# Start-up ordering of the key path for the first two heads in the attention block (ScalarE prologue, GpSimd rotary product, shared unrotated-key buffer)

A Trainium2 kernel in raw Bass, reviewed for correctness before it was run.

## The reference

~~~python
import numpy as np
import jax
import jax.numpy as jnp
def _softmax(x, axis=-1):
    return jax.nn.softmax(x, axis=axis)
def _gelu(x):
    return jax.nn.gelu(x, approximate=True)
def _silu(x):
    return jax.nn.silu(x)
def _sigmoid(x):
    return jax.nn.sigmoid(x)
def _layernorm(x, axis=-1, eps=1e-05):
    m = jnp.mean(x, axis=axis, keepdims=True)
    v = jnp.var(x, axis=axis, keepdims=True)
    return (x - m) / jnp.sqrt(v + eps)
def _scatter_add(tgt, idx, src, axis=0):
    return tgt.at[idx].add(src)
def _segment_sum(src, seg, n):
    return jax.ops.segment_sum(src, seg, n)
kernel_name = 'mk_seq_postln_d1_jaxref_r8_8416f4'
def setup_inputs(seed: int=0):
    np.random.seed(seed)
    _w = jnp.asarray
    def _L0_attn_setup():
        import jax, jax.numpy as jnp
        import numpy as np
        INFTY_APPROX = 1e+30
        ROTARY_BASE = 10000.0
        D_HEAD = 128
        def rope(x, base=ROTARY_BASE):
            *_, length, width = x.shape
            half = width // 2
            positions = jnp.arange(length)[:, None].astype(jnp.float32)
            ang_freqs = jnp.power(base, -jnp.arange(half) / half)[None, :]
            radians = positions * ang_freqs
            cos = jnp.cos(radians).astype(x.dtype)[None, None]
            sin = jnp.sin(radians).astype(x.dtype)[None, None]
            even, odd = jnp.split(x, 2, axis=-1)
            return jnp.concatenate([even * cos - odd * sin, even * sin + odd * cos], axis=-1)
        key = jax.random.key(seed)
        ks = jax.random.split(key, 5)
        B, T, M, H, D = (2, 256, 128, 8, D_HEAD)
        x = jax.random.normal(ks[0], (B, T, M), dtype=jnp.float32)
        scale = M ** (-0.5)
        wq = jax.random.normal(ks[1], (M, H, D), dtype=jnp.float32) * scale
        wk = jax.random.normal(ks[2], (M, H, D), dtype=jnp.float32) * scale
        wv = jax.random.normal(ks[3], (M, H, D), dtype=jnp.float32) * scale
        wo = jax.random.normal(ks[4], (H, D, M), dtype=jnp.float32) * scale
        return {'x': x, 'wq': wq, 'wk': wk, 'wv': wv, 'wo': wo}
    _L0_attn_in = _L0_attn_setup()
    def _L0_ffn_setup():
        import jax, jax.numpy as jnp
        import numpy as np
        EPS = 1e-12
        def rms_norm(t, gamma):
            n = jnp.maximum(jnp.linalg.norm(t, axis=-1, keepdims=True), EPS)
            scale = jnp.sqrt(jnp.asarray(t.shape[-1], t.dtype))
            return t / n * scale * gamma
        key = jax.random.key(seed)
        ks = jax.random.split(key, 4)
        b, s, d = (4, 512, 128)
        e, t = (8, 64)
        hidden = 4 * d
        return {'x': jax.random.normal(ks[0], (b, s, d), dtype=jnp.float32), 'gamma_x': jnp.ones((d,), dtype=jnp.float32), 'gamma_slot': jnp.ones((d,), dtype=jnp.float32), 'slot_embeds': jax.random.normal(ks[1], (e, t, d), dtype=jnp.float32), 'w1': jax.random.normal(ks[2], (d, hidden), dtype=jnp.float32) * (1.0 / np.sqrt(d)), 'w2': jax.random.normal(ks[3], (hidden, d), dtype=jnp.float32) * (1.0 / np.sqrt(hidden))}
    _L0_ffn_in = _L0_ffn_setup()
    _d = {'L0_attn_x': _L0_attn_in['x'], 'L0_attn_wq': _L0_attn_in['wq'], 'L0_attn_wk': _L0_attn_in['wk'], 'L0_attn_wv': _L0_attn_in['wv'], 'L0_attn_wo': _L0_attn_in['wo'], 'L0_ffn_gamma_x': _L0_ffn_in['gamma_x'], 'L0_ffn_gamma_slot': _L0_ffn_in['gamma_slot'], 'L0_ffn_slot_embeds': _L0_ffn_in['slot_embeds'], 'L0_ffn_w1': _L0_ffn_in['w1'], 'L0_ffn_w2': _L0_ffn_in['w2']}
    _x0 = _d['L0_attn_x']
    _d['L0_attn_x'] = jax.random.normal(jax.random.fold_in(jax.random.key(seed), 1), (8, 1024, 128), dtype=_x0.dtype)
    del _x0
    return _d
def reference(L0_attn_x, L0_attn_wq, L0_attn_wk, L0_attn_wv, L0_attn_wo, L0_ffn_gamma_x, L0_ffn_gamma_slot, L0_ffn_slot_embeds, L0_ffn_w1, L0_ffn_w2):
    def _L0_attn_ref(x, wq, wk, wv, wo):
        import jax, jax.numpy as jnp
        import numpy as np
        INFTY_APPROX = 1e+30
        ROTARY_BASE = 10000.0
        D_HEAD = 128
        def rope(x, base=ROTARY_BASE):
            *_, length, width = x.shape
            half = width // 2
            positions = jnp.arange(length)[:, None].astype(jnp.float32)
            ang_freqs = jnp.power(base, -jnp.arange(half) / half)[None, :]
            radians = positions * ang_freqs
            cos = jnp.cos(radians).astype(x.dtype)[None, None]
            sin = jnp.sin(radians).astype(x.dtype)[None, None]
            even, odd = jnp.split(x, 2, axis=-1)
            return jnp.concatenate([even * cos - odd * sin, even * sin + odd * cos], axis=-1)
        B, T, M = x.shape
        q = jnp.einsum('bim,mhd->bhid', x, wq)
        k = jnp.einsum('bim,mhd->bhid', x, wk)
        v = jnp.einsum('bim,mhd->bhid', x, wv)
        q = rope(q)
        k = rope(k)
        s = jnp.einsum('bhid,bhjd->bhij', q, k) / jnp.asarray(D_HEAD, q.dtype)
        i = jnp.arange(T)[:, None]
        j = jnp.arange(T)[None, :]
        mask = (i < j)[None, None]
        s = s - jnp.asarray(INFTY_APPROX, s.dtype) * mask
        p = jax.nn.softmax(s, axis=-1)
        o = jnp.einsum('bhij,bhjd->bhid', p, v)
        return jnp.einsum('bhid,hdm->bim', o, wo)
    def _L0_ffn_ref(x, gamma_x, gamma_slot, slot_embeds, w1, w2):
        import jax, jax.numpy as jnp
        import numpy as np
        EPS = 1e-12
        def rms_norm(t, gamma):
            n = jnp.maximum(jnp.linalg.norm(t, axis=-1, keepdims=True), EPS)
            scale = jnp.sqrt(jnp.asarray(t.shape[-1], t.dtype))
            return t / n * scale * gamma
        b, s, d = x.shape
        e, t, _ = slot_embeds.shape
        xn = rms_norm(x, gamma_x)
        se = rms_norm(slot_embeds, gamma_slot)
        logits = jnp.einsum('bsd,etd->bset', xn, se)
        dispatch = jax.nn.softmax(logits, axis=1)
        slots = jnp.einsum('bsd,bset->betd', xn, dispatch)
        h = jax.nn.gelu(slots @ w1, approximate=False)
        processed = h @ w2
        combine = jax.nn.softmax(logits.reshape(b, s, e * t), axis=-1)
        out = jnp.einsum('bnd,bsn->bsd', processed.reshape(b, e * t, d), combine)
        return out
    x = L0_attn_x
    x = _layernorm(x + _L0_attn_ref(x, L0_attn_wq, L0_attn_wk, L0_attn_wv, L0_attn_wo), axis=-1)
    x = _layernorm(x + _L0_ffn_ref(x, L0_ffn_gamma_x, L0_ffn_gamma_slot, L0_ffn_slot_embeds, L0_ffn_w1, L0_ffn_w2), axis=-1)
    return x
_drawn_inputs = setup_inputs
def setup_inputs(seed=0):
    import zlib
    import numpy as np
    out = dict(_drawn_inputs(seed))
    spreads = {'L0_ffn_gamma_x': (1.0, 0.2), 'L0_ffn_gamma_slot': (1.0, 0.2)}
    factors = {}
    for name, (base, spread) in spreads.items():
        noise = np.random.default_rng([zlib.crc32(name.encode()), seed]).standard_normal(out[name].shape)
        drawn = base * np.exp(spread * noise) if base else spread * noise
        out[name] = jnp.asarray(drawn.astype(out[name].dtype))
    for name, factor in factors.items():
        out[name] = (out[name] * factor).astype(out[name].dtype)
    return out
~~~

## The kernel before

This version failed with a data race:

~~~text
RaceCondition: Single-core race (core 0)
WRITE(unrot_k) without proper synchronization with prior op READ(unrot_k) which is Pool instruction #11, but this WRITE is only synchronized with Pool instructions through #9.
Prior Instruction I-987 :  PL TensorTensor wait:S[raw_made_k]>=1 out=[dt.float32@rot_k_set:[[1024, 128], [1, 1024]]] in=[dt.float32@unrot_k_set:[[1024, 128], [1, 1024]], dt.float32@rope_set:[[2048, 128], [1, 1024]]] op=AluOpType.mult  update:S[cos_made_k]++1
Current Instruction I-2368 : ACT Activation wait:S[sin_made_k]>=1 out=[dt.float32@unrot_k_set:[[1024, 128], [1, 1024]]] in=[dt.float32@ps_turn_set:[[1024, 128], [1, 1024]], 0, 1, 0] func=ActivationFunctionType.Copy  update:S[raw_made_k]++1
~~~

Parts that the change does not touch are left out, as marked.

~~~python
from contextlib import ExitStack
import numpy as np
import concourse.bass as bass
from concourse import mybir
P = 128
BANK = 512
ALU = mybir.AluOpType
ACT = mybir.ActivationFunctionType
AX = mybir.AxisListType
F32 = mybir.dt.float32
F32R = mybir.dt.float32r
BF16 = mybir.dt.bfloat16
ROTARY_BASE = 10000.0
MASKED = -1e30
LN_EPS = 1e-5
UNSEEN = 3e38
WQ_HI, WQ_LO, WK_HI, WK_LO = range(4)
class Scope:
    def __init__(self, nc, ctx):
        self.nc, self.ctx = nc, ctx
    def sb(self, name, shape, dt):
        return self.ctx.enter_context(self.nc.sbuf_tensor(name, shape, dt))
    def ps(self, name, shape):
        return self.ctx.enter_context(self.nc.psum_tensor(name, shape, F32))
    def sem(self, name):
        return self.ctx.enter_context(self.nc.semaphore(name))
# ... lines 27 to 32 left out
class Kept:
    def __init__(self, s, H, T, N, F):
        NT, D = T // P, P
# ... lines 36 to 90 left out
TILES = (7, 6, 5, 4, 3, 2, 1, 0)
WIDTH = {t: P * (t + 1) for t in TILES}
PROBS_AT = {t: sum(WIDTH[u] for u in TILES if u > t) for t in TILES}
SLOT_FILLS = {"v": (0, 1), "s32": (1, 1), "k": (2, -1), "q": (3, -1), "s4": (4, 0), "s7": (5, 0),
              "s6": (6, 0), "s5": (7, 0), "s10": (8, 0)}
SLOT_OFFSET = {"s4": 192}
SLOT_TILES = {"s7": (7,), "s6": (6,), "s5": (5,), "s4": (4,), "s32": (3, 2), "s10": (1, 0)}
NB_SLOT = len(SLOT_FILLS)
TURN_FILLS = {"5b": (0, 1, (5, 4, 6)), "4a": (1, 1, (4, 0, 4)), "7a": (2, 1, (7, 0, 4)), "2": (3, 1, (2, 0, 3)),
              "5a": (4, 1, (5, 0, 4)), "3": (5, 1, (3, 0, 4)), "10": (6, 1, (1, 0, 2), (0, 0, 1)),
              "4b": (6, 0, (4, 4, 5)), "7b": (7, 0, (7, 4, 8)), "6b": (8, 0, (6, 4, 7)), "6a": (9, 0, (6, 0, 4))}
NB_TURN = 10
TURNS_OF_NO_HEAD = 6
TURN_AT = {"4b": 3 * P}
X_STEP = 2
FIRST_HEADS = 2
# ... lines 107 to 122 left out
def attention_block(nc, x, x_cols, wq, wk, wv, wo, rope_c, rope_s, gamma_x, gamma_slot, slots, w1, kept, y_t, inv_rows):
    B, T, M = x.shape
    H = wq.shape[1]
    NT = T // P
    D = P
    heads = B * H
    assert NT == 8 and H == 8 and B % 2 == 0
    with ExitStack() as ctx:
# ... lines 131 to 167 left out
        raw_made = [s.sem(f"raw_made_{n}") for n in "qk"]
        cos_made = [s.sem(f"cos_made_{n}") for n in "qk"]
        swap_landed = [s.sem(f"swap_landed_{n}") for n in "qk"]
        sin_made = [s.sem(f"sin_made_{n}") for n in "qk"]
# ... lines 172 to 186 left out
        NC = slots.shape[0] * slots.shape[1] // P
# ... lines 188 to 240 left out
        def _(sp):
# ... lines 242 to 272 left out
            def step(head):
# ... lines 274 to 281 left out
                if is_step(head, heads - 3):
                    sp.dma_start(kept.y_in, y_t[0, :, :]).then_inc(ahead_landed, 16)
                if is_step(head, heads - 2):
                    last = head.step(1).made()
                    sp.wait_ge(swap_landed[0], (last - 1) * 32)
                    sp.dma_start(kept.x_row, x[0, :, :].rearrange("(t p) m -> p t m", p=P)).then_inc(ahead_landed, 16)
                    sp.wait_ge(swap_landed[1], (last - 1) * 32)
                    sp.wait_ge(cos_made[1], last)
                    sp.dma_start(kept.se_raw, slots.rearrange("e t d -> (e t) d").rearrange("(c p) d -> p c d", p=P))\
                      .then_inc(se_landed, 16)
                    sp.dma_start(kept.w1_raw, w1).then_inc(small_landed, 16)
                    sp.dma_start(kept.gammas[:, 0:1], gamma_x.rearrange("(p a) -> p a", a=1)).then_inc(small_landed, 16)
                    sp.dma_start(kept.gammas[:, 1:2], gamma_slot.rearrange("(p a) -> p a", a=1)).then_inc(small_landed, 16)
            for half in range(2):
                sp.dma_start(kept.x_raw[:, half_cols(half)], x_cols[0, :, half_cols(half)])\
                  .then_inc(first_x_landed[half], 16)
            for i, table in enumerate((rope_c, rope_s)):
                sp.dma_start(kept.rope[:, i, :], table).then_inc(rope_landed[i], 16)
            steps(sp, step, 16)
        @block.gpsimd
        def _(pool):
            pool.memset(kept.minus_half[:, :], -0.5).then_inc(consts, 1)
            pool.memset(ident[:, :], 0.0).then_inc(consts, 1)
            pool.memset(causal[:, :], 0.0).then_inc(consts, 1)
            pool.wait_ge(consts, 3)
            pool.affine_select(out=ident[:, :], in_=ident[:, :], compare_op=ALU.not_equal, fill=1.0,
                               base=0, pattern=[[-1, P]], channel_multiplier=1).then_inc(consts, 1)
            pool.affine_select(out=causal[:, T - P:T], in_=causal[:, T - P:T], compare_op=ALU.is_ge, fill=MASKED,
                               base=0, pattern=[[-1, P]], channel_multiplier=1).then_inc(consts, 1)
            def mul_cos_k(head):
                if not head.live():
                    return
                if head.step(-1).live():
                    pool.wait_ge(lo_made[1], head.step(-1).made())
                pool.wait_ge(raw_made[1], head.made())
                pool.tensor_tensor(rot[1][:, :], unrot[1][:, :], kept.rope[:, 0, :], ALU.mult).then_inc(cos_made[1], 1)
            def mul_sin(which, head):
                if not head.live():
                    return
                pool.wait_ge(swap_landed[which], head.number() * 32)
                pool.tensor_tensor(swapped[which][:, :], swapped[which][:, :], kept.rope[:, 1, :],
                                   ALU.mult).then_inc(sin_made[which], 1)
            def rotate_add(which, head):
                if not head.live():
                    return
                pool.wait_ge(cos_made[which], head.made() * (2 - which))
                pool.wait_ge(sin_made[which], head.made())
                pool.tensor_tensor(rot[which][:, :], rot[which][:, :], swapped[which][:, :],
                                   ALU.add).then_inc(rotated[which], 1)
            def split_lo(which, head):
                if not head.live():
                    return
                pool.wait_ge(hi_made[which], head.made())
                out = qk[head.par][which]
                pool.tensor_tensor(out[:, 1, :], rot[which][:, :], f32(out[:, 0, :]), ALU.subtract)\
                    .then_inc(lo_made[which], 1)
            def add_y(head):
                if not head.live():
                    return
                if head.no == 0:
                    if head.step(-1).live():
                        pool.wait_ge(y_stored, head.batch() * 16)
                    for g in range(2):
                        pool.wait_ge(y_scaled[g], head.made())
                    pool.tensor_scalar(y_sum[:, :], y_head[:, :], 1.0, 1.0, ALU.mult, ALU.mult).then_inc(y_added, 1)
                else:
                    pool.wait_ge(y_added, head.step(-1).made())
                    for g in range(2):
                        pool.wait_ge(y_scaled[g], head.made())
                    pool.tensor_tensor(y_sum[:, :], y_sum[:, :], y_head[:, :], ALU.add).then_inc(y_added, 1)
            def step(head):
                before, after = head.step(-1), head.step(1)
                mul_cos_k(after)
                mul_sin(1, after)
                rotate_add(1, after)
                mul_sin(0, after)
                rotate_add(0, after)
                split_lo(1, after)
                split_lo(0, after)
                if is_step(head, heads - 1):
                    norm_ahead()
                if not is_step(head, heads):
                    add_y(before)
            def norm_ahead():
                done = [0]
                def step(ins):
                    done[0] += 1
                    ins.then_inc(norm_step, 1)
                    pool.wait_ge(norm_step, done[0])
                pool.memset(kept.z_row_first[:, :, P:P + 1], 1.0).then_inc(ones_made, 1)
                pool.wait_ge(stats_b, 1)
                kept.first_norm(pool, step, slice(0, NT)).then_inc(normed, 1)
                pool.wait_ge(normed, 1)
                pool.wait_ge(se_squared, NC)
                rms = kept.rms[:, 0:NC]
                step(pool.tensor_scalar(rms, kept.stats[:, 1, 0:NC, 0], 1e-24, 1.0, ALU.max, ALU.mult))
                step(pool.tensor_tensor(rms, rms, kept.minus_half[:, 0:NC], ALU.pow))
                for c in range(NC):
                    last = pool.tensor_scalar(kept.se_row[:, c, :], kept.se_raw[:, c, :], kept.rms[:, c:c + 1],
                                              float(P) ** 0.5, ALU.mult, ALU.mult)
                last.then_inc(se_norm, 1)
            pool.sem_inc(raw_made[0], 2)
            first = Head(0, 0, heads)
            pool.wait_ge(rope_landed[0], 16)
            mul_cos_k(first)
            pool.wait_ge(rope_landed[1], 16)
            pool.wait_ge(lo_made[0], 1)
            steps(pool, step, 16)
        @block.scalar
        def _(act):
            def exp(name, head, i=0):
                if not head.live():
                    return
                t = SLOT_TILES[name][i]
                act.wait_ge(maxed[t], head.made())
                act.activation(probs_tile(t), score_tile(name, head, i), ACT.Exp, scale=-1.0,
                               bias=neg_max[:, head.par, t:t + 1],
                               accum_out=sums[:, head.par, t:t + 1]).then_inc(exped[t], 1)
            def raw_k(head):
                if not head.live():
                    return
                act.wait_ge(filled["k"], head.made())
                if head.step(-1).live():
                    act.wait_ge(sin_made[1], head.step(-1).made())
                act.activation(unrot[1][:, :], slot("k", head), ACT.Copy).then_inc(raw_made[1], 1)
            def raw_q(head):
                if not head.live():
                    return
                if head.step(-1).live():
                    act.wait_ge(sin_made[0], head.step(-1).made())
                act.wait_ge(filled["q"], head.made() * 2)
                for place, half in enumerate((0, 1)):
                    if place == 1:
                        act.wait_ge(cos_made[0], head.made() * 2 - 1)
                    act.activation(unrot[0][:, half_cols(half)], slot("q", head)[:, half_cols(half)],
                                   ACT.Copy).then_inc(raw_made[0], 1)
            def split_hi(which, head):
                if not head.live():
                    return
                act.wait_ge(rotated[which], head.made())
                act.activation(qk[head.par][which][:, 0, :], rot[which][:, :], ACT.Copy).then_inc(hi_made[which], 1)
            def split_v_hi(head):
                if not head.live(-2, -2):
                    return
                _, _, v_pair, tiles = v_of(head)
                act.wait_ge(filled["v"], head.made() + 2)
                act.activation(v_pair[:, 0, tiles, :, :], v_sums(head).rearrange("p (t i d) -> p t i d", t=4, i=2),
                               ACT.Copy).then_inc(v_hi, 1)
            def turn(name, head, weighed=None):
                if not head.live():
                    return
                if weighed is not None and head.step(-1).live():
                    act.wait_ge(weighed, head.step(-1).made())
                act.wait_ge(turned, head.turns(name))
                for hi, src in turn_views(name, head, 0):
                    last = act.activation(hi, src, ACT.Copy)
                last.then_inc(turn_hi, 1)
            def turn_shared(before, head):
                act.wait_ge(turned, head.turns("4b"))
                if before.live():
                    act.wait_ge(high_done, before.made())
                    for hi, src in turn_views("10", before, 0):
                        last = act.activation(hi, src, ACT.Copy)
                if head.live():
                    for hi, src in turn_views("4b", head, 0):
                        last = act.activation(hi, src, ACT.Copy)
                last.then_inc(turn_hi, 1)
            def split_x_hi(head, half):
                act.wait_ge(x_landed, head.batch() * 16 + 16)
                act.activation(x_half(head, half, 0), kept.x_raw[:, half_cols(half)], ACT.Copy).then_inc(x_hi, 1)
            def split_rest_hi(n, part, scale):
                act.wait_ge(rest_landed, 32)
                act.activation(kept.w[:, FIRST_HEADS:H, part, :],
                               rest_raw[n][:, 0:(H - FIRST_HEADS) * D].rearrange("p (h d) -> p h d", d=D),
                               ACT.Copy, scale=scale).then_inc(rest_hi, 1)
            for n, w in (("k", wk), ("q", wq)):
                act.dma_start(w_first[n], w[:, 0:FIRST_HEADS, :].rearrange("m h d -> m (h d)"))\
                   .then_inc(w_landed[n], 16)
            for n, w in (("k", wk), ("q", wq)):
                act.dma_start(w_raw[n][:, 0:D // 2], w[:, 0, D // 2:D]).then_inc(crossed_landed, 16)
            act.wait_ge(consts, 1)
            act.activation(inv[:, 0, :], kept.minus_half[:, :], ACT.Exp)
            for half in range(2):
                act.wait_ge(first_x_landed[half], 16)
                act.activation(kept.x_t[0][:, 0, half_cols(half)], kept.x_raw[:, half_cols(half)], ACT.Copy)\
                   .then_inc(first_x_hi, 1)
            act.dma_start(w_raw["v"], wv.rearrange("d h m -> d (h m)")).then_inc(w_landed["v"], 16)
            act.dma_start(w_raw["o"].rearrange("p (h m) -> p h m", h=H), wo.rearrange("h d m -> d h m"))\
               .then_inc(w_landed["o"], 16)
            first, second = Head(0, 0, heads), Head(0, 1, heads)
            for n, w in (("k", wk), ("q", wq)):
                act.dma_start(rest_raw[n][:, 0:(H - FIRST_HEADS) * D], w[:, FIRST_HEADS:H, :].rearrange("m h d -> m (h d)"))\
                   .then_inc(rest_landed, 16)
            act.wait_ge(crossed_landed, 32)
            for which, n, scale in ((1, "k", 1.0), (0, "q", 1.0 / P)):
                act.wait_ge(w_landed[n], 16)
                act.activation(crossed[which][0], w_crossed[n], ACT.Copy, scale=scale).then_inc(crossed_hi, 1)
            raw_k(first)
            split_rest_hi("k", WK_HI, 1.0)
            split_rest_hi("q", WQ_HI, 1.0 / P)
            raw_k(second)
            split_hi(1, first)
            split_hi(0, first)
            act.wait_ge(wvo_made, 1)
            act.activation(wvo_part(0), slot("k", first), ACT.Copy).then_inc(wvo_hi, 1)
            def step(head):
                before, after = head.step(-1), head.step(1)
                if before.live():
                    split_v_hi(before)
                if not is_step(head, 0):
                    split_hi(0, head)
                turn("4a", before)
                turn("7a", before)
                exp("s32", before, 1)
                exp("s32", before, 0)
                if not is_step(head, 0):
                    raw_k(after)
                    raw_q(after)
                turn("2", before, low_done)
                turn("5a", before)
                exp("s4", head)
                if is_step(head, 0):
                    raw_q(after)
                    exp("s7", head)
                    split_v_hi(head.step(-2))
                turn("3", before)
                turn_shared(before, head)
                if is_step(head, heads):
                    act.wait_ge(z_turned, 1)
                    act.activation(kept.z_t[:, 0, :], z_slot, ACT.Copy).then_inc(z_hi, 1)
                if not is_step(head, 0):
                    exp("s7", head)
                for half in range(2):
                    if loads_x(head, half):
                        split_x_hi(head, half)
                exp("s6", head)
                split_hi(1, after)
                turn("7b", head)
                turn("6b", head)
                exp("s5", head)
                if is_step(head, 0):
                    split_v_hi(before)
                exp("s10", head, 1)
                exp("s10", head, 0)
                turn("6a", head, split_done)
                turn("5b", head)
            steps(act, step, 16)
        @block.vector
        def _(dve):
            def rowmax(name, head, i=0):
                if not head.live():
                    return
                t = SLOT_TILES[name][i]
                dve.wait_ge(filled[name], head.made())
                tile = score_tile(name, head, i)
                dve.tensor_tensor_reduce(tile, tile, causal[:, T - WIDTH[t]:T], -1.0, UNSEEN, ALU.add, ALU.min,
                                         neg_max[:, head.par, t:t + 1]).then_inc(maxed[t], 1)
            def invert(head):
                if not head.live():
                    return
                for t in TILES:
                    dve.wait_ge(exped[t], head.made())
                dve.reciprocal(inv[:, head.par, :], sums[:, head.par, :]).then_inc(inverted, 1)
            def mul_cos_q(head):
                if not head.live():
                    return
                if head.step(-1).live():
                    dve.wait_ge(lo_made[0], head.step(-1).made())
                dve.wait_ge(filled["q"], head.made() * 2 - 1)
                for place, half in enumerate((1, 0)):
                    if place == 1:
                        dve.wait_ge(raw_made[0], head.made() * 2 - 1)
                    dve.tensor_tensor(rot[0][:, half_cols(half)], slot("q", head)[:, half_cols(half)],
                                      kept.rope[:, 0, half_cols(half)], ALU.mult).then_inc(cos_made[0], 1)
            def turn(name, head):
                if not head.live():
                    return
                dve.wait_ge(turn_hi, head.turns(name))
                for (hi, src), (lo, _) in zip(turn_views(name, head, 0), turn_views(name, head, 1)):
                    last = dve.tensor_tensor(lo, src, f32(hi), ALU.subtract)
                last.then_inc(turn_lo, 1)
            def turn_shared(before, head):
                dve.wait_ge(turn_hi, head.turns("4b"))
                if before.live():
                    for (hi, src), (lo, _) in zip(turn_views("10", before, 0), turn_views("10", before, 1)):
                        last = dve.tensor_tensor(lo, src, f32(hi), ALU.subtract)
                if head.live():
                    for (hi, src), (lo, _) in zip(turn_views("4b", head, 0), turn_views("4b", head, 1)):
                        last = dve.tensor_tensor(lo, src, f32(hi), ALU.subtract)
                last.then_inc(turn_lo, 1)
            def split_v_lo(head):
                if not head.live(-2, -2):
                    return
                _, _, v_pair, tiles = v_of(head)
                dve.wait_ge(v_hi, head.made() + 2)
                dve.tensor_tensor(v_pair[:, 1, tiles, :, :], v_sums(head).rearrange("p (t i d) -> p t i d", t=4, i=2),
                                  f32(v_pair[:, 0, tiles, :, :]), ALU.subtract).then_inc(v_lo, 1)
            def scale_y(g, head):
                if not head.live():
                    return
                dve.wait_ge((low_done, split_done)[g], head.made())
                dve.wait_ge(inv_landed, head.made() * 16)
                if head.step(-1).live():
                    dve.wait_ge(y_added, head.step(-1).made())
                tiles = slice(4 * g, 4 * g + 4)
                dve.tensor_tensor(y_head[:, g * BANK:(g + 1) * BANK].rearrange("d (p t) -> d p t", t=4),
                                  ps_y[:, g, :].rearrange("d (t p) -> d p t", p=P),
                                  inv_b[:, :].rearrange("d (p t) -> d p t", t=NT)[:, :, tiles],
                                  ALU.mult).then_inc(y_scaled[g], 1)
            def split_x_lo(head, half):
                dve.wait_ge(x_hi, head.batch() * 2 + (half + 1))
                dve.tensor_tensor(x_half(head, half, 1), kept.x_raw[:, half_cols(half)], f32(x_half(head, half, 0)),
                                  ALU.subtract).then_inc(x_lo, 1)
            def split_slots():
                dve.wait_ge(small_landed, 48)
                dve.tensor_tensor(kept.gamma_both[:, :], kept.gammas[:, 0:1], kept.gammas[:, 1:2], ALU.mult).then_inc(se_hi, 1)
                dve.wait_ge(se_turned, 1)
                dve.wait_ge(se_hi, 1)
                dve.tensor_scalar(kept.se_t[:, 0, :], se_slot, kept.gamma_both[:, 0:1], None, ALU.mult).then_inc(se_hi, 1)
                dve.wait_ge(se_hi, 2)
                dve.scalar_tensor_tensor(kept.se_t[:, 1, :], se_slot, kept.gamma_both[:, 0:1], f32(kept.se_t[:, 0, :]),
                                         ALU.mult, ALU.subtract).then_inc(se_lo, 1)
            def split_rest_lo(n, hi, lo, scale):
                raw_w = rest_raw[n][:, 0:(H - FIRST_HEADS) * D].rearrange("p (h d) -> p h d", d=D)
                dve.wait_ge(rest_hi, ("k", "q").index(n) + 1)
                dve.scalar_tensor_tensor(kept.w[:, FIRST_HEADS:H, lo, :], raw_w, scale,
                                         f32(kept.w[:, FIRST_HEADS:H, hi, :]), ALU.mult, ALU.subtract)\
                   .then_inc(w_lo[n], 1)
            def step(head):
                before, after = head.step(-1), head.step(1)
                if not is_step(head, 0):
                    mul_cos_q(after)
                invert(before)
                if is_step(head, heads - 1):
                    dve.wait_ge(ahead_landed, 32)
                    dve.wait_ge(tokens_turned, 1)
                    dve.tensor_tensor(kept.res, token_slot.rearrange("p (t m) -> p t m", m=D), kept.x_row,
                                      ALU.add).then_inc(tokens_added, 1)
                turn("2", before)
                rowmax("s4", head)
                if is_step(head, 0):
                    mul_cos_q(after)
                turn("5a", before)
                if is_step(head, heads):
                    dve.wait_ge(normed, 1)
                    for t in range(NT):
                        last = dve.tensor_scalar(kept.z_row_first[:, t, 0:D], kept.res[:, t, :],
                                                 kept.neg_mean[:, 0, t:t + 1], kept.z_scale[:, t:t + 1], ALU.add, ALU.mult)
                    last.then_inc(z_made, 1)
                rowmax("s7", head)
                if is_step(head, 0):
                    split_rest_lo("k", WK_HI, WK_LO, 1.0)
                    split_v_lo(head.step(-2))
                turn("3", before)
                turn_shared(before, head)
                if is_step(head, heads):
                    split_slots()
                rowmax("s6", head)
                for half in range(2):
                    if loads_x(head, half):
                        split_x_lo(head, half)
                if is_step(head, heads - 1):
                    dve.wait_ge(tokens_added, 1)
                    for t in range(NT):
                        last = dve.bn_stats(kept.stats[:, 0, t, :], kept.res[:, t, :])
                    last.then_inc(stats_a, 1)
                    dve.wait_ge(stats_a, 1)
                    for t in range(NT):
                        last = dve.bn_aggr(kept.mv[:, 0, t, :], kept.stats[:, 0, t, :])
                    last.then_inc(stats_b, 1)
                rowmax("s5", head)
                if is_step(head, 0):
                    split_rest_lo("q", WQ_HI, WQ_LO, 1.0 / P)
                turn("7b", head)
                turn("6b", head)
                if is_step(head, 0):
                    split_v_lo(before)
                rowmax("s10", head, 0)
                rowmax("s10", head, 1)
                if is_step(head, heads - 1):
                    dve.wait_ge(se_landed, 16)
                    for c in range(NC):
                        dve.tensor_tensor_reduce(kept.se_sq[:, c, :], kept.se_raw[:, c, :], kept.se_raw[:, c, :], 1.0, 0.0,
                                                 ALU.mult, ALU.add, kept.stats[:, 1, c, 0:1]).then_inc(se_squared, 1)
                turn("6a", head)
                turn("5b", head)
                scale_y(1, before)
                if is_step(head, heads):
                    dve.wait_ge(z_hi, 1)
                    dve.tensor_tensor(kept.z_t[:, 1, :], z_slot, f32(kept.z_t[:, 0, :]), ALU.subtract).then_inc(z_lo, 1)
                    dve.tensor_copy(kept.w1_s[:, 0, :], kept.w1_raw).then_inc(w1_hi, 1)
                    dve.wait_ge(w1_hi, 1)
                    dve.tensor_tensor(kept.w1_s[:, 1, :], kept.w1_raw, f32(kept.w1_s[:, 0, :]), ALU.subtract)\
                       .then_inc(w1_lo, 1)
                split_v_lo(head)
                rowmax("s32", head, 1)
                rowmax("s32", head, 0)
                turn("4a", head)
                scale_y(0, before)
                turn("7a", head)
            def split_first_w(n, hi, lo, scale):
# ... lines 683 to 697 left out
            def first_cos_sin_q():
                for place, half in enumerate((1, 0)):
                    cols = half_cols(half)
                    dve.wait_ge(filled["q"], place + 1)
                    dve.tensor_tensor(rot[0][:, cols], slot("q", first)[:, cols], kept.rope[:, 0, cols],
                                      ALU.mult).then_inc(cos_made[0], 1)
                    dve.wait_ge(crossed_filled, place + 2)
                    last = dve.tensor_tensor(swapped[0][:, cols], both_y[:, cols], kept.rope[:, 1, cols], ALU.mult)
                last.then_inc(sin_made[0], 1)
            def first_add(which):
                dve.wait_ge(sin_made[which], 1)
                dve.wait_ge(cos_made[which], 2 - which)
                dve.tensor_tensor(rot[which][:, :], rot[which][:, :], swapped[which][:, :],
                                  ALU.add).then_inc(rotated[which], 1)
# ... lines 712 to 737 left out
        def _(pe):
# ... lines 739 to 842 left out
            def step(head):
# ... lines 844 to 895 left out
                elif after.live():
                    pe.wait_ge(raw_made[0], after.made() * 2)
                    pe.wait_ge(cos_made[0], after.made() * 2)
                scores("s7", head)
                if is_step(head, 0):
                    pe.wait_ge(raw_made[0], after.made() * 2)
                    pe.wait_ge(cos_made[0], after.made() * 2)
                    project_v(head.step(-2))
                turn("3", before, ("2", before))
# ... lines 905 to 956 left out
FFN_TURN = {"proc": 0, "z0": 1, "z1": 0, "slots": 1}
def ffn_block(nc, x, kept, y_t, c_rows, r_rows, slots, w1, w2, out):
    B, T, D = x.shape
    N = slots.shape[0] * slots.shape[1]
    F = w1.shape[1]
    NT, NC, FC = T // P, N // P, F // P
# ... lines 963 to 1496 left out
def build(nc, x, wq, wk, wv, wo, gamma_x, gamma_slot, slots, w1, w2, rope_c, rope_s, x_cols, out):
    B, T, M = x.shape
    H = wq.shape[1]
    y_t = nc.dram_tensor("y_t", (B, M, T), F32, kind="Internal").ap()
    inv_rows = nc.dram_tensor("inv_rows", (2, T), F32, kind="Internal").ap()
    c_rows = nc.dram_tensor("c_rows", (2, slots.shape[0] * slots.shape[1]), F32, kind="Internal").ap()
    r_rows = nc.dram_tensor("r_rows", (2, T), F32, kind="Internal").ap()
# ... lines 1504 to 1507 left out
_INS = ["L0_attn_x", "L0_attn_wq", "L0_attn_wk", "L0_attn_wv", "L0_attn_wo", "L0_ffn_gamma_x",
        "L0_ffn_gamma_slot", "L0_ffn_slot_embeds", "L0_ffn_w1", "L0_ffn_w2"]
def kernel(**inputs):
# ... lines 1511 to 1518 left out
    args = [nc.dram_tensor(n, a.shape, mybir.dt.from_np(a.dtype), kind="ExternalInput").ap()
            for n, a in arrays.items()]
    out = nc.dram_tensor("out_0", shape, F32, kind="ExternalOutput").ap()
# ... lines 1522 to 1525 left out
~~~

## The change

The attention block software-pipelines 64 heads over all engines with hand-written semaphores. The first head gets its rotated halves from extra "crossed" projections, so VectorE makes its sine products and no swap DMA is needed. The change makes ScalarE wait for GpSimd's cosine product of the first key before it copies the second key into the same `unrot[1]` buffer. Later heads keep their existing waits.

~~~diff
--- before.py
+++ after.py
@@ -478,8 +478,9 @@
                 act.activation(crossed[which][0], w_crossed[n], ACT.Copy, scale=scale).then_inc(crossed_hi, 1)
             raw_k(first)
             split_rest_hi("k", WK_HI, 1.0)
             split_rest_hi("q", WQ_HI, 1.0 / P)
+            act.wait_ge(cos_made[1], 1)
             raw_k(second)
             split_hi(1, first)
             split_hi(0, first)
             act.wait_ge(wvo_made, 1)
~~~

## The check

The check is the build for the chip, then a run in the instruction-level simulator with its race detector on. The run must end, and the outputs must be finite and agree with the reference within bounds. The ways it can end:

A. it passes
B. a data race: two accesses to the same memory (SBUF, PSUM or DRAM) that nothing orders, a PSUM bank conflict among them
C. a semaphore race: a wait that different increments can meet, or an increment or clear that is not ordered with a wait and can change what the wait sees
D. deadlock or hang: instructions wait on each other for ever, whether the build finds the cycle, the simulator stops, or the run times out
E. NaN or inf turns up in an output or on the way
F. wrong values: finite, but they differ from the reference by more than the check allows
G. a read of memory that was never written or still holds another tile's data, or an access out of bounds
H. the build refuses the kernel: no space, an operand or instruction that the hardware rules do not allow, or a check of the builder such as low-precision accumulation
I. the chip stops the program with an error

## The review, before the run

**The reported race.** `unrot[1]` is a single buffer. ScalarE writes it in `raw_k`. GpSimd reads it in `mul_cos_k`, and the swap DMA reads it for heads numbered 1 and up.

`raw_k(second)` guards its write with `act.wait_ge(sin_made[1], head.step(-1).made())`, which is a wait for 1. In steady state GpSimd makes that increment in `mul_sin(1, ...)`, issued after `mul_cos_k` of the same head, so it covers the cosine read. For the first head the increment must come from outside GpSimd's `mul_sin`, because GpSimd's `steps` only calls it with `after`. The value 1 therefore says nothing about GpSimd's read.

The new `act.wait_ge(cos_made[1], 1)` waits on the increment attached to the reading instruction itself. The first head has no swap (`head.number() * 32` is 0 for it), so no other reader is visible. This race is closed.

**Later trips of `raw_k`.** For the third head the wait is `sin_made[1] >= 2`. That increment is GpSimd's `mul_sin(1, second)`. It follows `mul_cos_k(second)` on the same queue, and its `swap_landed[1] >= 32` covers the DMA read. The same holds up to head 64. Step 0 skips `raw_k(after)`, so the second key is written only once.

**Deadlock.** GpSimd's `mul_cos_k(first)` needs `rope_landed[0] >= 16` and `raw_made[1] >= 1`. SP issues the rope loads before its steps. `raw_k(first)` sits ahead of the new wait in ScalarE's program. GpSimd's earlier `consts >= 3` is met by its own three memsets. Nothing that the wait needs lies behind it, so there is no cycle.

**Semaphore counts.** Only `mul_cos_k` increments `cos_made[1]` in the code shown, by 1 per head. The second increment needs `raw_made[1] >= 2`, which ScalarE produces after the new wait, so exactly one increment can meet it. `first_add(1)` waits for `2 - which = 1` of the same semaphore, which is consistent. GpSimd's `sem_inc(raw_made[0], 2)` precedes the cosine product, so it is ordered before ScalarE's `raw_q(second)`. VectorE's wait for 3 is then 2 + 1.

**`rot[1]`.** `mul_cos_k(second)` waits for `lo_made[1] >= 1`. The first head's low split should follow `hi_made`, and so ScalarE's read.

**`rot[0]` and the query PSUM halves.** `mul_cos_q(second)` waits for `lo_made[0] >= 1`. VectorE takes half 1 and then half 0; ScalarE takes half 0 and then half 1. Each crosses over on the other's count of 3, so they do not read the same half together. The Trainium skill's PSUM page says two engines on one bank and quadrant collide even when both only read. This handshake respects that.

**`unrot[0]`.** The first head does not use it, and `raw_q`'s later overwrites wait for `sin_made[0]`. It has no analogue of the key race.

**Numerics and bounds.** The change alters no operand, shape, dtype or address, and adds no reads. It costs a start-up stall of at most roughly one GpSimd [128, 1024] product.

**Least trust.** The doubtful place is the SP swap into `swapped[1]` for the second head, whose code is not shown. In steady state ScalarE runs `split_hi(1, head)`, which waits for `rotated[1]`, before `raw_k(after)`. There `raw_made[1]` alone would already imply that the old `swapped[1]` has been read.

In the prologue `raw_k(second)` runs before `split_hi(1, first)`. If SP waits only for `raw_made[1] >= 2`, the DMA could overwrite `swapped[1]` while `first_add(1)` reads it on VectorE. The new wait does not order that add. An explicit wait on `rotated[1]` in SP would close this, and the visible helpers usually spell out such waits. VectorE's own waits for the rope tables, and the reuse of `both_y` and the `ps_turn` region at start-up, are hidden too.

The earlier run stopped at its first race, so later start-up accesses have not been exercised in this form. That keeps a second race as the main alternative.

A 64%, B 19%, C 3%, D 4%, E 1%, F 5%, G 2%, H 1%, I 1%.

Forecast: A.

## The result

The version passed the check. It also gave the right result on a Trainium2 chip.

## Why

**The key buffer at start-up decides the result.** The version before differs from this one by one line, and it failed with the race on `unrot_k`. The tool's prior instruction waits for `raw_made_k>=1` and raises `cos_made_k`, so it is `mul_cos_k(first)` on GpSimd. The current instruction waits for `sin_made_k>=1`, which in `raw_k` is `head.step(-1).made()` equal to 1, so it is `raw_k(second)` on ScalarE.

The old wait did not cover the read because of who raised the count. On GpSimd, `mul_sin(1, after)` is called only with `after`, so the first head's increment of `sin_made[1]` does not come from there. The report agrees: the write was ordered only through Pool instruction #9, while the read is #11.

The added line `act.wait_ge(cos_made[1], 1)` waits on the increment attached to that reading instruction, `.then_inc(cos_made[1], 1)`. ScalarE meets it before `raw_k(second)`. The read is therefore complete before the buffer is written again.

**No cycle.** In ScalarE's order, `raw_k(first)` comes before the new wait. GpSimd's `mul_cos_k(first)` needs `raw_made[1] >= 1`, which `raw_k(first)` raises, and `rope_landed[0] >= 16`, which SP's load raises ahead of SP's steps. ScalarE then waits for GpSimd, and GpSimd, up to that product, waits for nothing behind the new line in the code shown.

**The count has one meaning.** Among the code shown, only `mul_cos_k` raises `cos_made[1]`. Its second increment needs `raw_made[1] >= 2`, which `raw_k(second)` produces after the wait. Only the first product can satisfy the wait.

**Later heads need no such line.** For the third head `raw_k` waits for `sin_made[1] >= 2`. That increment comes from `mul_sin(1, second)`, which follows `mul_cos_k(second)` in GpSimd's program and itself waits for `swap_landed[1] >= 32`. So one count covers GpSimd's product and, if the swap DMAs whose lines are left out read `unrot[1]`, their reads too.

**Small slips, none of them run:**
- Placed before `raw_k(first)`, the wait would deadlock. ScalarE would wait for `cos_made[1]`, while GpSimd would wait for the `raw_made[1]` that ScalarE raises only later.
- With the value 2, it would also deadlock, since the second product needs `raw_k(second)`, which stands behind the wait.
- With `cos_made[0]`, which in the lines shown VectorE raises for the query, the wait would not name GpSimd's read; whether that read was ordered some other way, through VectorE's program, depends on lines left out.
- Placed after `raw_k(second)`, it would come too late to protect the write.

**The query side.** `first_cos_sin_q` reads the query straight from its PSUM slot, so `unrot[0]` has no first-head reader in the lines shown. For the second head, VectorE takes half 1 and ScalarE half 0. Each crosses only when the other's count is 3: `raw_made[0]` is 2 from `pool.sem_inc(raw_made[0], 2)` plus one copy, and `cos_made[0]` is 2 from the first head plus one product.

**What is not settled.** The lines that issue the swap DMAs into `swapped[1]` are left out. What orders the second head's swap after `first_add(1)` cannot be read here. The pass shows only that the detector found nothing there. Whether the version before would have given wrong values is also unknown, since its run stopped at the race.

## On a chip

A simulator pass leaves open whether an instruction's semaphore increment on silicon really means that all its reads are over. For the new wait this rests on the GPSIMD page of the Trainium skill, which says that an instruction completes only when reads and writes are done on all eight cores, and on the right result that this version gave on a Trainium2 chip. That chip result does not by itself prove every ordering, because a race may stay hidden in a given run.

## The review in hindsight

The forecast was right. The deciding step was the question of who makes the first increment of `sin_made[1]`: "GpSimd's `steps` only calls it with `after`". From this the review saw that the old wait could not cover GpSimd's read and that the new one sits on the reading instruction itself. It then closed the deadlock by placing `raw_k(first)` ahead of the wait.

Its doubt about the swap into `swapped[1]` was fair, given that the issuing code is left out, and the run flagged nothing there.

One statement went too far: "a start-up stall of at most roughly one GpSimd [128, 1024] product". `mul_cos_k(first)` also waits for `rope_landed[0]`, so the stall could include a table load. No timing is shown, and this does not affect the check.

## What to carry to other kernels

When a prologue treats the first trip differently, recheck every steady-state wait that spans it: the same semaphore value may be raised there by another engine and no longer cover the read it stood for. Check that the wait covers the completion of each instruction that reads the buffer. Then check that whatever those instructions need from the waiting engine, directly or through other engines, comes earlier in that engine's own program, and that no other increment can meet the value.
